# A change to a kernel

A Trainium2 kernel in raw Bass. Each change is traced through the code before it is run; then its result is given, and at the end why.

## The inputs

The reference program's inputs, by name, type and shape:

~~~text
x: float32 [128, 32, 512]
cond_128: float32 [128, 128]
fside_S_0: float32 [32]
L0_cond_weight: float32 [32, 8, 9]
L0_cond_c_weight: float32 [32, 128]
L0_ffn_base_W: float32 [512, 512]
L0_ffn_base_b: float32 [512]
L0_ffn_router_W: float32 [15, 512]
L0_ffn_router_b: float32 [15]
L0_ffn_A: float32 [8, 16, 512]
L0_ffn_B: float32 [8, 512, 16]
L0_ffn_expert_map: int32 [15]
~~~

## The kernel

This version passes the check below. Parts that the changes do not touch are left out, as marked.

~~~python
from contextlib import ExitStack
import concourse.bass as bass
from concourse import mybir
F32 = mybir.dt.float32
BF16 = mybir.dt.bfloat16
F32R = mybir.dt.float32r
I32 = mybir.dt.int32
ALU = mybir.AluOpType
ACT = mybir.ActivationFunctionType
AX_X = mybir.AxisListType.X
P = 128
N, C, L = 128, 32, 512
TAPS, GROUPS, PAD = 9, 4, 4
E, R = 8, 16
ROUTES = 2 * E - 1
TOP = E
LORA_SCALE = 32.0 / 16.0
LOWEST = -3.0e38
CG = C // GROUPS
BP = P // CG
Q = P // CG
TILES = N * C // P
BLK = L // BP
BLKI = BLK + 1
MK = BLK // 2
EDGE = P // 2
START = 4
RUNS = BP // 4
HR = E * R
FRONT = HR + ROUTES + 1
WIDE = FRONT + L
BANK = 512
HALF = L // 2
XRING = 4
URING = 4
UNROLL = 4
WARM_UP, WARM_BETWEEN = 9, 3
W_OWN, W_REACH = (0, 2, 4, 6), (1, 3, 5, 7)
W_SUM, W_QUARTERS = (8, 9, 11, 12), (10, 13)
W_ALL = 14
W_PIECES = (slice(0, 2), slice(2, 4), slice(4, 8), slice(8, 11), slice(11, 14))
def build(nc, x_first, x_units, x_edges, x_rows, conv_w, cond, wide_w, up_w, biases, expert_map, out):
    ctx = ExitStack()
    with ctx:
        def sb(name, shape, dt=F32):
            return ctx.enter_context(nc.sbuf_tensor(name, shape, dt))
        def pb(name, shape):
            return ctx.enter_context(nc.psum_tensor(name, shape, F32))
        def sem(name):
            return ctx.enter_context(nc.semaphore(name))
        conv_sb = sb("conv_sb", [P, W_ALL, P])
        conv_hi = sb("conv_hi", [P, W_ALL, P], F32R)
        conv_lo = sb("conv_lo", [P, W_ALL, P], F32R)
        cond_in_sb = sb("cond_in_sb", [P, N + C + GROUPS])
        cond_t_sb = cond_in_sb[:, 0:N]
        cond_w_in_sb = cond_in_sb[:, N:N + C].rearrange("p (g o) -> p g o", g=GROUPS)
        conv_b_sb = cond_in_sb[:, N + C:]
        cond_w_sb = sb("cond_w_sb", [P, GROUPS, BP, CG])
        cond_sb = sb("cond_sb", [P, GROUPS, N])
        wide_sb = sb("wide_sb", [P, RUNS, WIDE])
        wide_hi = sb("wide_hi", [P, RUNS, WIDE], F32R)
        wide_lo = sb("wide_lo", [P, RUNS, WIDE], F32R)
        biases_sb = sb("biases_sb", [P, L + ROUTES])
        base_b_sb = biases_sb[:, 0:L]
        router_b_sb = biases_sb[:, L:]
        up_sb = sb("up_sb", [P, L])
        up_hi = sb("up_hi", [P, L], F32R)
        up_lo = sb("up_lo", [P, L], F32R)
        map_i = sb("map_i", [P, ROUTES], I32)
        map_f = sb("map_f", [P, ROUTES])
# ... lines 71 to 86 left out
        y_hi = [sb(f"y_hi{i}", [P, RUNS, P], F32R) for i in range(2)]
        y_lo = [sb(f"y_lo{i}", [P, RUNS, P], F32R) for i in range(2)]
        logits = [sb(f"logits{i}", [P, ROUTES]) for i in range(2)]
        minus_best = [sb(f"minus_best{i}", [P, 1]) for i in range(2)]
        top = [sb(f"top{i}", [P, TOP]) for i in range(2)]
        exps = [sb(f"exps{i}", [P, ROUTES]) for i in range(2)]
        total = [sb(f"total{i}", [P, 1]) for i in range(2)]
        inv = [sb(f"inv{i}", [P, 1]) for i in range(2)]
# ... lines 95 to 108 left out
        cond_ps = hwt_bank[:, :].rearrange("p (g n) -> p g n", g=GROUPS)
        conv_w_in = [sem(f"conv_w_in{i}") for i in range(len(W_PIECES))]
        cond_in = sem("cond_in")
        cond_w_ready = sem("cond_w_ready")
        wide_in = [sem(f"wide_in{i}") for i in range(RUNS)]
        up_in = sem("up_in")
        biases_in = sem("biases_in")
        map_in = sem("map_in")
        zeros_ready = sem("zeros_ready")
        conv_hi_ready = sem("conv_hi_ready")
        conv_lo_first = sem("conv_lo_first")
        conv_lo_ready = sem("conv_lo_ready")
        x_loaded = [sem(f"x_loaded{i}") for i in range(START)]
        x_hi_ready = sem("x_hi_ready")
        x_lo_first = sem("x_lo_first")
        x_lo_ready = sem("x_lo_ready")
        cond_summed = sem("cond_summed")
        cond_biased = sem("cond_biased")
# ... lines 127 to 130 left out
        map_ready = sem("map_ready")
# ... lines 132 to 147 left out
        conv_done = sem("conv_done")
        y_rows_ready = sem("y_rows_ready")
        y_ready = sem("y_ready")
        y_hi_ready = sem("y_hi_ready")
        y_lo_first = sem("y_lo_first")
        y_lo_ready = sem("y_lo_ready")
        front_done = sem("front_done")
        linear_done = sem("linear_done")
        logits_ready = sem("logits_ready")
        top_ready = sem("top_ready")
        best_ready = sem("best_ready")
        exps_ready = sem("exps_ready")
        inv_ready = sem("inv_ready")
# ... lines 161 to 171 left out
        def steps_of(eng, step):
            for t in range(UNROLL):
                step(t, t, t // 2, t // 4)
            with eng.Fori(1, TILES // UNROLL - 2) as group:
                for k in range(UNROLL):
                    step(group * UNROLL + k, k, group * (UNROLL // 2) + k // 2, group)
            for t in range(TILES - 2 * UNROLL, TILES + 1):
                step(t, t % UNROLL, t // 2, t // 4)
        def from_tile(t, least):
            return not isinstance(t, int) or t >= least
        def up_to_tile(t, most):
            return not isinstance(t, int) or t <= most
        def x_low(ops, i, ready):
            ops.tensor_tensor(x_lo[i][:, :, :], x_in[i][:, :, :], x_hi[i][:, :, :].bitcast(F32),
                              ALU.subtract).then_inc(ready, 1)
# ... lines 187 to 190 left out
        def sums_of(t, k):
            if isinstance(t, int) and t >= TILES - 2:
                return conv_banks[:, :, :] if t == TILES - 2 else wide_ps[0][:, :, :]
            return wide_ps[k % 2][:, :, :]
# ... lines 195 to 200 left out
        def rest_of(t, k):
            return sums_of(t, k)[:, 0, FRONT + HALF:FRONT + HALF + ROUTES]
        def weight_of(t, k):
            return sums_of(t, k)[:, 0, FRONT + HALF + 2 * E:FRONT + HALF + 2 * E + ROUTES]
        block = ctx.enter_context(nc.Block())
        @block.sync
        def _(sync):
            def load_wide(r):
                sync.dma_start(wide_sb[:, r, :], wide_w[:, r, :]).then_inc(wide_in[r], 16)
            def load_x(i):
                sync.dma_start(x_in[i][:, :, :], x_first[i]).then_inc(x_loaded[i], 16)
            def load_conv(piece):
                own = W_PIECES[piece]
                sync.dma_start(conv_sb[:, own, :], conv_w[:, own, :])\
                    .then_inc(conv_w_in[piece], 16)
            def load_terms(t, i):
                sync.dma_start(terms[i][:, :, :, :], x_units[t - START])\
                    .then_inc(terms_loaded[i], 16)
            def load_edges(p, j):
                sync.dma_start(edges[j][:, :, :, :], x_edges[p - START // 2])\
                    .then_inc(edges_loaded[j], 16)
# ... lines 222 to 230 left out
            load_x(2)
            sync.wait_ge(wide_in[1], 16)
            load_x(3)
            load_terms(START, 0)
            sync.dma_start(biases_sb[:, :], biases.partition_broadcast(P)).then_inc(biases_in, 16)
            sync.wait_ge(wide_in[3], 16)
            load_conv(3)
            load_edges(START // 2, 0)
            load_terms(START + 1, 1)
            sync.dma_start(up_sb[:, :], up_w).then_inc(up_in, 16)
            sync.wait_ge(x_loaded[3], 16)
            sync.dma_start(xr[0][:, :], x_rows[0]).then_inc(xr_loaded[0], 16)
            load_terms(START + 2, 2)
            load_edges(START // 2 + 1, 1)
            sync.dma_start(xr[1][:, :], x_rows[1]).then_inc(xr_loaded[1], 16)
            load_conv(4)
            load_terms(START + 3, 3)
            def step(t, k, p, q):
                if from_tile(t, 2):
                    sync.wait_ge(out_added, t - 1)
                    sync.dma_start(out[t - 2], xr[(k - 2) % XRING][:, :])\
                        .then_inc(stored[(k - 2) % XRING], 16)
                if from_tile(t, 1) and up_to_tile(t, TILES - 2):
                    i = (k + 1) % XRING
                    if from_tile(t, 3):
                        sync.wait_ge(stored[i], (t - 3 - i) * 4 + 16)
                    sync.dma_start(xr[i][:, :], x_rows[t + 1]).then_inc(xr_loaded[i], 16)
                if up_to_tile(t, TILES - 9):
                    sync.wait_ge(terms_lo_ready, t + 1)
                    load_terms(t + 8, k % URING)
                    if k % 2 == 0:
                        sync.wait_ge(edge_lo_ready, p + 1)
                        load_edges(p + 4, k // 2)
# ... lines 264 to 268 left out
            for i in range(XRING):
                sync.wait_ge(stored[i], 16 * (TILES // XRING + (1 if i == last else 0)))
        @block.scalar
        def _(act):
            for piece in range(2):
                own = W_PIECES[piece]
                act.dma_start(conv_sb[:, own, :], conv_w[:, own, :]).then_inc(conv_w_in[piece], 16)
            act.wait_ge(zeros_ready, 1)
            nc.scalar.activation(zero_exp[:, :], zeros[:, 0:1], ACT.Exp)
            act.dma_start(cond_in_sb[:, :], cond).then_inc(cond_in, 16)
            act.dma_start(map_i[:, :], expert_map.partition_broadcast(P)).then_inc(map_in, 16)
            def conv_high(piece):
                own = W_PIECES[piece]
                act.wait_ge(conv_w_in[piece], 16)
                nc.scalar.activation(conv_hi[:, own, :], conv_sb[:, own, :], ACT.Copy)\
                    .then_inc(conv_hi_ready, 1)
            def x_high(i):
                act.wait_ge(x_loaded[i], 16)
                nc.scalar.activation(x_hi[i][:, :, :], x_in[i][:, :, :], ACT.Copy)\
                    .then_inc(x_hi_ready, 1)
            def wide_high(runs):
                for r in runs:
                    act.wait_ge(wide_in[r], 16)
                    nc.scalar.activation(wide_hi[:, r, :], wide_sb[:, r, :], ACT.Copy)\
                        .then_inc(wide_hi_ready, 1)
            def exponentials(t, k):
                act.wait_ge(best_ready, t + 1)
                nc.scalar.activation(exps[k % 2][:, :], logits[k % 2][:, :], ACT.Exp,
                                     bias=minus_best[k % 2][:, 0:1],
                                     accum_out=total[k % 2][:, :]).then_inc(exps_ready, 1)
            def odd_up(t, i):
                act.wait_ge(terms_loaded[i], (t - START - i) * (16 // URING) + 16)
                if from_tile(t, START + 1):
                    act.wait_ge(differences_ready, t - START)
                nc.scalar.copy(odd_ps, terms[i][:, 1, :, :]).then_inc(odd_ready, 1)
# ... lines 304 to 315 left out
            def y_high(t, k):
                act.wait_ge(y_ready, t + 1)
                if from_tile(t, 2):
                    act.wait_ge(linear_done, t - 1)
                nc.scalar.activation(y_hi[k % 2][:, :, :], y[k % 2][:, :, :], ACT.Copy)\
                    .then_inc(y_hi_ready, 1)
            def hw_high(t, k):
                if from_tile(t, 2):
                    act.wait_ge(out_done, t - 1)
                act.wait_ge(hwt_done, t + 1)
                nc.scalar.activation(hw_hi[k % 2][:, :], hwt_of(t), ACT.Copy)\
                    .then_inc(hw_hi_ready, 1)
            conv_high(0)
            x_high(0)
            wide_high(range(1))
            conv_high(1)
            x_high(1)
            wide_high(range(1, RUNS - 1))
            y_high(0, 0)
            wide_high(range(RUNS - 1, RUNS))
            conv_high(2)
            x_high(2)
            x_high(3)
            odd_up(START, 0)
            y_high(1, 1)
            exponentials(0, 0)
            terms_high(START, 0)
            conv_high(3)
            edge_high(START // 2, 0)
            act.wait_ge(up_in, 16)
            nc.scalar.activation(up_hi[:, :], up_sb[:, :], ACT.Copy, scale=LORA_SCALE)\
                .then_inc(up_hi_ready, 1)
            def step(t, k, p, q):
                if from_tile(t, 1) and up_to_tile(t, TILES - 2):
                    y_high(t + 1, k + 1)
                if isinstance(t, int) and t == TILES - 1:
                    exponentials(t, k)
                    hw_high(t - 1, k - 1)
                    return
                if from_tile(t, 1):
                    hw_high(t - 1, k - 1)
                if from_tile(t, 1) and up_to_tile(t, TILES - 1):
                    exponentials(t, k)
                if from_tile(t, 1) and up_to_tile(t, TILES - 5):
                    terms_high(t + 4, k)
                    if k % 2 == 0:
                        edge_high(p + 2, k // 2)
                if up_to_tile(t, TILES - 6):
                    odd_up(t + 5, (k + 1) % URING)
                if isinstance(t, int) and t == 1:
                    conv_high(4)
# ... lines 367 to 371 left out
        def _(pool):
# ... lines 373 to 382 left out
            def conv_low_later(piece):
                pool.wait_ge(conv_hi_ready, piece + 1)
                conv_low(nc.gpsimd, piece, conv_lo_ready)
            def x_low_later(i):
                pool.wait_ge(x_hi_ready, i + 1)
                x_low(nc.gpsimd, i, x_lo_ready)
            conv_low_later(1)
            x_low_later(1)
            pool.wait_ge(map_in, 16)
            nc.gpsimd.tensor_copy(map_f[:, :], map_i[:, :]).then_inc(map_ready, 1)
            conv_low_later(2)
            x_low_later(2)
            x_low_later(3)
            def bias_rows(t, k):
                pool.wait_ge(xr_loaded[k], (t - k) * 4 + 16)
                nc.gpsimd.tensor_tensor(xr[k][:, :], xr[k][:, :], base_b_sb[:, :], ALU.add)\
                    .then_inc(xr_biased, 1)
            def terms_low(t, i):
                pool.wait_ge(terms_hi_ready, t - START + 1)
                nc.gpsimd.tensor_tensor(terms_lo[i % 2][:, :, :, :], terms[i][:, :, :, :],
                                        terms_hi[i % 2][:, :, :, :].bitcast(F32), ALU.subtract)\
                    .then_inc(terms_lo_ready, 1)
            def edge(p, j):
                pool.wait_ge(edges_loaded[j], (p - START // 2 - j) * 8 + 16)
                nc.gpsimd.tensor_tensor(edges[j][:, 0, :, :], edges[j][:, 0, :, :],
                                        edges[j][:, 1, :, :], ALU.subtract).then_inc(edge_ready, 1)
            def edge_low(p, j):
                pool.wait_ge(edge_hi_ready, p - START // 2 + 1)
                nc.gpsimd.tensor_tensor(edge_lo[:, :, :], edges[j][:, 0, :, :],
                                        edge_hi[:, :, :].bitcast(F32), ALU.subtract)\
                    .then_inc(edge_lo_ready, 1)
            def y_low(t, k, tiles=1):
                pool.wait_ge(y_hi_ready, t + 1)
                nc.gpsimd.tensor_tensor(y_lo[k % 2][:, :, :], y[k % 2][:, :, :],
                                        y_hi[k % 2][:, :, :].bitcast(F32), ALU.subtract)\
                    .then_inc(y_lo_ready, tiles)
            y_low(1, 1, 2)
            edge(START // 2, 0)
            conv_low_later(3)
            def step(t, k, p, q):
                if isinstance(t, int) and t == 0:
                    terms_low(t + 4, k)
                    edge_low(p + 2, k // 2)
                    pool.wait_ge(biases_in, 16)
                    bias_rows(t, k)
                    return
                if isinstance(t, int) and t == 1:
                    y_low(t + 1, k + 1)
                    bias_rows(t, k)
                else:
                    if up_to_tile(t, TILES - 1):
                        bias_rows(t, k)
                    if up_to_tile(t, TILES - 2):
                        y_low(t + 1, k + 1)
                if up_to_tile(t, TILES - 5):
                    terms_low(t + 4, k)
                    if k % 2 == 0:
                        edge_low(p + 2, k // 2)
                    elif up_to_tile(t, TILES - 7):
                        edge(p + 3, 1 - k // 2)
                if isinstance(t, int) and t == 1:
                    conv_low_later(4)
            steps_of(pool, step)
        @block.tensor
        def _(pe):
            def keep_warm(bank, count):
                for n in range(count):
                    nc.tensor.matmul(bank, zeros[:, 0:P], zeros[:, :], start=True, stop=True)
            X_HIGH, X_W_REST, X_REST = (conv_hi, x_hi), (conv_lo, x_hi), (conv_hi, x_lo)
            def conv_first(t, products=(X_HIGH, X_W_REST, X_REST)):
                for w, a in products:
                    for j, blocks in ((W_OWN[t], t % 2), (W_REACH[t], 1 - t % 2)):
                        mm = nc.tensor.matmul(first_ps[:, t % 2, :, :], w[:, j, :],
                                              a[t][:, :, blocks:blocks + BLK],
                                              start=w is conv_hi and a is x_hi and j == W_OWN[t],
                                              stop=a is x_lo and j == W_REACH[t])
                return mm
            def conv_first_late(t):
                pe.wait_ge(x_lo_ready, t)
                pe.wait_ge(conv_lo_ready, 2)
                pe.wait_ge(y_rows_ready, t - 1)
                conv_first(t).then_inc(conv_done, 1)
            def conv(t, g, p):
                h = g % 2
                pe.wait_ge(terms_lo_ready, t - START + 1)
# ... lines 468 to 483 left out
            FRONT_BANK, NEXT_BANK = 0, 1
            HIGH, W_REST, Y_REST = (y_hi, wide_hi), (y_hi, wide_lo), (y_lo, wide_hi)
            def linear(t, k, runs, banks=(FRONT_BANK, NEXT_BANK),
                       products=(HIGH, W_REST, Y_REST), last=(RUNS - 1, Y_REST)):
                for r in runs:
                    for product in products:
                        a, w = product
                        for b in banks:
                            columns = (0, FRONT + HALF) if b == FRONT_BANK else (FRONT + HALF, WIDE)
                            mm = nc.tensor.matmul(
                                sums_of(t, k)[:, b, 0:columns[1] - columns[0]], a[k % 2][:, r, :],
                                w[:, r, columns[0]:columns[1]],
                                start=r == 0 and product is HIGH,
                                stop=r == last[0] and product is last[1])
                return mm
            def cond_sums(groups):
                for g in groups:
                    mm = nc.tensor.matmul(cond_ps[:, g, :],
                                          cond_w_sb[:, g, :, :].rearrange("p r o -> p (r o)"),
                                          cond_t_sb[:, :], start=True, stop=True)
                mm.then_inc(cond_summed, 1)
# ... lines 505 to 529 left out
            for t in range(2):
# ... lines 531 to 540 left out
                else:
                    pe.wait_ge(conv_lo_ready, 1)
                    conv_first(t, (X_W_REST,))
                    pe.wait_ge(x_lo_ready, 1)
                conv_first(t, (X_REST,)).then_inc(conv_done, 1)
            pe.wait_ge(cond_biased, 1)
            cond_sums(range(2, GROUPS))
            keep_warm(wide_ps[1][:, 1, :], WARM_BETWEEN)
            def first_step():
                runs = range(RUNS)
                pe.wait_ge(y_hi_ready, 1)
                for r in runs:
                    pe.wait_ge(wide_hi_ready, r + 1)
                    linear(0, 0, (r,), products=(HIGH,))
                for r in runs[:RUNS // 2]:
                    pe.wait_ge(wide_lo_ready, r + 1)
                    linear(0, 0, (r,), products=(W_REST,))
                pe.wait_ge(y_lo_first, 1)
                linear(0, 0, runs, products=(Y_REST,), last=(RUNS - 1, W_REST))
                pe.wait_ge(wide_lo_ready, RUNS)
                for bank, done in ((FRONT_BANK, front_done), (NEXT_BANK, linear_done)):
                    linear(0, 0, runs[RUNS // 2:], (bank,), (W_REST,), (RUNS - 1, W_REST))\
                        .then_inc(done, 1)
                conv_first_late(2)
                conv_first_late(3)
            def last_steps(t, k):
                if t == TILES - 2:
                    pe.wait_ge(y_lo_ready, t + 1)
                    pe.wait_ge(y_rows_ready, TILES)
                    linear(t, k, range(RUNS), (FRONT_BANK,)).then_inc(front_done, 1)
                    turn_hw(t - 1, k - 1)
                    linear(t, k, range(2), (NEXT_BANK,))
                    pe.wait_ge(y_lo_ready, t + 2)
                    pe.wait_ge(out_added, t - 1)
                    linear(t + 1, k + 1, range(RUNS), (FRONT_BANK,)).then_inc(front_done, 1)
                    up(t - 1, k - 1)
                    linear(t, k, range(2, RUNS), (NEXT_BANK,)).then_inc(linear_done, 1)
                elif t == TILES - 1:
                    turn_hw(t - 1, k - 1)
                    linear(t, k, range(RUNS), (NEXT_BANK,)).then_inc(linear_done, 1)
                    turn_hw(t, k)
                    up(t - 1, k - 1)
                else:
                    up(t - 1, k - 1, ((FRONT_BANK,), (NEXT_BANK,)))
            def step(t, k, p, q):
                runs = range(RUNS)
                if isinstance(t, int) and t >= TILES - 2:
                    return last_steps(t, k)
                if isinstance(t, int) and t == 0:
                    first_step()
                else:
                    pe.wait_ge(y_lo_ready, t + 1)
                    if from_tile(t, 2):
                        pe.wait_ge(out_added, t - 1)
                    linear(t, k, runs, (FRONT_BANK,)).then_inc(front_done, 1)
                    turn_hw(t - 1, k - 1)
                    linear(t, k, runs[:3], (NEXT_BANK,))
                    up(t - 1, k - 1)
                    linear(t, k, runs[3:], (NEXT_BANK,)).then_inc(linear_done, 1)
                if from_tile(t, 1) and up_to_tile(t, TILES - 4):
                    conv(t + 3, (k + 3) % GROUPS, p + 2)
            steps_of(pe, step)
        @block.vector
        def _(dve):
            def add_out(t, k):
                dve.wait_ge(xr_biased, t + 1)
                dve.wait_ge(out_done, t + 1)
                rows = xr[k][:, :].rearrange("p (b n) -> p b n", b=2)
                nc.vector.tensor_tensor(rows, linear_sums(t, k), rows, ALU.add)\
                    .then_inc(out_added, 1)
            def condition_first(t):
                dve.wait_ge(conv_done, t + 1)
                c = cond_sb[:, t, 0:Q]
                nc.vector.tensor_tensor(
                    y_rows[t % 2][:, :, :, :],
                    first_ps[:, t % 2, :, :].rearrange("p n (k a) -> p n a k", a=2),
                    c.unsqueeze(2).unsqueeze(3).to_broadcast([P, Q, 2, MK]), ALU.add)\
                    .then_inc(y_rows_ready, 1)
            def condition(t, g, q):
                h = g % 2
                shared, other = 1 - h, h
                rows = y_rows[h]
                reached = slice(EDGE, P) if h == 0 else slice(0, EDGE)
                dve.wait_ge(conv_done, t + 1)
                c = cond_sb[:, g, bass.ds(q * Q, Q)]
                nc.vector.tensor_tensor(rows[:, :, shared, :], conv_ps[:, h, 0, :, :],
                                        c.unsqueeze(2).to_broadcast([P, Q, MK]), ALU.add)\
                    .then_inc(common_ready, 1)
                dve.wait_ge(common_ready, t - START + 1)
                nc.vector.tensor_tensor(rows[:, :, other, :], conv_ps[:, h, 1, :, :],
                                        rows[:, :, shared, :], ALU.add).then_inc(own_ready, 1)
                dve.wait_ge(own_ready, t - START + 1)
                nc.vector.tensor_tensor(rows[reached, :, shared, :], edge_ps[reached],
                                        rows[reached, :, shared, :], ALU.add)\
                    .then_inc(y_rows_ready, 1)
            def difference(t, i):
                dve.wait_ge(odd_ready, t - START + 1)
                nc.vector.tensor_tensor(terms[i][:, 0, :, :], terms[i][:, 0, :, :], odd_ps,
                                        ALU.subtract).then_inc(differences_ready, 1)
            def choose(t, k):
                i = k % 2
                dve.wait_ge(front_done, t + 1)
                nc.vector.tensor_tensor(logits[i][:, :], sums_of(t, k)[:, 0, HR:HR + ROUTES],
                                        router_b_sb[:, :], ALU.add).then_inc(logits_ready, 1)
                dve.wait_ge(logits_ready, t + 1)
                nc.vector.tensor_reduce(minus_best[i][:, :], logits[i][:, :], AX_X, ALU.max,
                                        negate=True).then_inc(best_ready, 1)
                nc.vector.max(top[i][:, :], logits[i][:, :]).then_inc(top_ready, 1)
            def mark(t, k):
                i = k % 2
                if not from_tile(t, 1):
                    dve.wait_ge(top_ready, 1)
                nc.vector.match_replace(rest_of(t, k), top[i][:, :], logits[i][:, :], LOWEST)\
                    .then_inc(rest_ready, 1)
            def weigh(t, k):
                i = k % 2
                dve.wait_ge(exps_ready, t + 1)
                nc.vector.reciprocal(inv[i][:, :], total[i][:, :]).then_inc(inv_ready, 1)
                dve.wait_ge(rest_ready, t + 1)
                nc.vector.scalar_tensor_tensor(out=weight_of(t, k), in0=rest_of(t, k),
                                               scalar=LOWEST, in1=exps[i][:, :],
                                               op0=ALU.is_equal, op1=ALU.mult)\
                    .then_inc(weight_ready, 1)
                dve.wait_ge(weight_ready, t + 1)
                nc.vector.tensor_tensor(spread[i][:, :, :], is_expert[:, :, :],
                                        weight_of(t, k).unsqueeze(1).to_broadcast([P, E, ROUTES]),
                                        ALU.mult).then_inc(spread_ready, 1)
                dve.wait_ge(spread_ready, t + 1)
                nc.vector.tensor_reduce(expert_w[i][:, :], spread[i][:, :, :], AX_X, ALU.add)\
                    .then_inc(expert_w_ready, 1)
                if from_tile(t, 2):
                    dve.wait_ge(hwt_done, t - 1)
                dve.wait_ge(inv_ready, t + 1)
                dve.wait_ge(expert_w_ready, t + 1)
                nc.vector.scalar_tensor_tensor(
                    out=hw[i][:, :].rearrange("p (e r) -> p e r", e=E),
                    in0=sums_of(t, k)[:, 0, 0:HR].rearrange("p (e r) -> p e r", e=E),
                    scalar=inv[i][:, 0:1],
                    in1=expert_w[i][:, :].unsqueeze(2).to_broadcast([P, E, R]),
                    op0=ALU.mult, op1=ALU.mult).then_inc(hw_ready, 1)
            def turn(t, k):
                dve.wait_ge(y_rows_ready, t + 1)
                if from_tile(t, 2):
                    dve.wait_ge(y_lo_ready, t - 1)
                nc.vector.transpose(
                    y[k % 2][:, :, :].rearrange("p r (n o) -> p n r o", n=Q),
                    y_rows[k % 2][:, :, :, :].rearrange("p n a k -> p n (a k)"))\
                    .then_inc(y_ready, 1)
            def hw_low(t, k):
                if from_tile(t, 1) and up_to_tile(t, TILES - 2):
                    dve.wait_ge(top_ready, t + 2)
                dve.wait_ge(hw_hi_ready, t + 1)
                if from_tile(t, 2):
                    dve.wait_ge(out_done, t - 1)
                nc.vector.tensor_tensor(hw_lo[k % 2][:, :], hwt_of(t),
                                        hw_hi[k % 2][:, :].bitcast(F32), ALU.subtract)\
                    .then_inc(hw_lo_ready, 1)
# ... lines 698 to 701 left out
            def wide_low(r):
                dve.wait_ge(wide_hi_ready, r + 1)
                nc.vector.tensor_tensor(wide_lo[:, r, :], wide_sb[:, r, :],
                                        wide_hi[:, r, :].bitcast(F32), ALU.subtract)\
                    .then_inc(wide_lo_ready, 1)
            def bias_condition(n):
                groups = slice(2 * n, 2 * n + 2)
                dve.wait_ge(cond_summed, n + 1)
                nc.vector.tensor_tensor(
                    cond_sb[:, groups, :], cond_ps[:, groups, :],
                    conv_b_sb[:, groups].unsqueeze(2).to_broadcast([P, 2, N]), ALU.add)\
                    .then_inc(cond_biased, 1)
                dve.wait_ge(cond_biased, n + 1)
            wide_low(0)
            dve.wait_ge(map_ready, 1)
            for e in range(E):
                nc.vector.tensor_scalar(is_expert[:, e, :], map_f[:, :], float(e), None,
                                        ALU.is_equal).then_inc(is_expert_ready, 1)
            bias_condition(0)
            condition_first(0)
            turn(0, 0)
            wide_low(1)
            dve.wait_ge(y_hi_ready, 1)
            nc.vector.tensor_tensor(y_lo[0][:, :, :], y[0][:, :, :],
                                    y_hi[0][:, :, :].bitcast(F32), ALU.subtract)\
                .then_inc(y_lo_first, 1)
            wide_low(2)
            wide_low(3)
            condition_first(1)
            turn(1, 1)
            bias_condition(1)
            difference(START, 0)
            dve.wait_ge(biases_in, 16)
            choose(0, 0)
            mark(0, 0)
            dve.wait_ge(is_expert_ready, E)
            weigh(0, 0)
            def step(t, k, p, q):
                if isinstance(t, int) and t < START - 2:
                    condition_first(t + 2)
                elif up_to_tile(t, TILES - 3):
                    condition(t + 2, (k + 2) % GROUPS, q + (k + 2) // GROUPS)
                if up_to_tile(t, TILES - 3):
                    turn(t + 2, k + 2)
                if isinstance(t, int) and t == 0:
                    dve.wait_ge(up_hi_ready, 1)
                    nc.vector.scalar_tensor_tensor(out=up_lo[:, :], in0=up_sb[:, :],
                                                   scalar=LORA_SCALE,
                                                   in1=up_hi[:, :].bitcast(F32), op0=ALU.mult,
                                                   op1=ALU.subtract).then_inc(up_lo_ready, 1)
                    return hw_low(0, 0)
                if isinstance(t, int) and t == 1:
                    add_out(0, 0)
                if up_to_tile(t, TILES - 5):
                    difference(t + 4, k)
                if up_to_tile(t, TILES - 1):
                    choose(t, k)
                if isinstance(t, int) and t == TILES - 1:
                    add_out(t - 2, (k - 2) % UNROLL)
                    dve.wait_ge(top_ready, t + 1)
                    mark(t, k)
                    weigh(t, k)
                    hw_low(t - 1, k - 1)
                    return
                if from_tile(t, 2):
                    hw_low(t - 1, k - 1)
                if isinstance(t, int) and t == 1:
                    dve.wait_ge(top_ready, t + 1)
                if up_to_tile(t, TILES - 1):
                    mark(t, k)
                    weigh(t, k)
                if from_tile(t, 2) and up_to_tile(t, TILES - 3):
                    add_out(t - 1, (k - 1) % UNROLL)
            steps_of(dve, step)
            add_out(TILES - 2, (TILES - 2) % UNROLL)
            dve.wait_ge(xr_biased, TILES)
# ... lines 778 to 782 left out
def kernel(x, cond_128, fside_S_0, L0_cond_weight, L0_cond_c_weight, L0_ffn_base_W, L0_ffn_base_b,
# ... lines 784 to 826 left out
    given = {
# ... lines 828 to 830 left out
        "x_rows": x.reshape(N // Q, Q, GROUPS, CG, L).transpose(0, 2, 1, 3, 4).reshape(TILES, P, L),
        "conv_w": conv.reshape(W_ALL, P, P).transpose(1, 0, 2),
        "cond": np.concatenate([np.asarray(cond_128).T, np.asarray(L0_cond_c_weight).T,
                                np.tile(np.asarray(fside_S_0).reshape(GROUPS, CG).T, (BP, 1))],
                               axis=1),
        "wide_w": np.concatenate(columns, axis=2),
        "up_w": np.asarray(L0_ffn_B).transpose(0, 2, 1).reshape(E * R, L),
        "biases": np.concatenate([L0_ffn_base_b, L0_ffn_router_b]),
        "expert_map": L0_ffn_expert_map,
    }
    nc = bacc.Bacc("TRN2", target_bir_lowering=False, num_devices=1)
    arrays, args = {}, []
    for name, a in given.items():
        a = np.ascontiguousarray(a)
        arrays[name] = a
        args.append(nc.dram_tensor(name, a.shape, mybir.dt.from_np(a.dtype),
                                   kind="ExternalInput").ap())
    out = nc.dram_tensor("out", (TILES, P, L), F32, kind="ExternalOutput").ap()
# ... lines 849 to 853 left out
~~~

## The check

Each version is built for the chip and then run in the instruction-level simulator with its race detector on. The run must end, and the outputs must be finite and agree with the reference within bounds. A version can fail by a data race, a semaphore race, a deadlock, NaN or inf, wrong values, a read of memory that it has not written, or a refusal by the build. The simulator fills memory that was never written with NaN and refuses most reads of bytes that still belong to an earlier tile.

## Change 1, to the kernel above

~~~diff
--- before.py
+++ after.py
@@ -34,12 +34,12 @@
 XRING = 4
 URING = 4
 UNROLL = 4
-WARM_UP, WARM_BETWEEN = 9, 3
+WARM_UP, WARM_BETWEEN = 9, 2
 W_OWN, W_REACH = (0, 2, 4, 6), (1, 3, 5, 7)
 W_SUM, W_QUARTERS = (8, 9, 11, 12), (10, 13)
 W_ALL = 14
 W_PIECES = (slice(0, 2), slice(2, 4), slice(4, 8), slice(8, 11), slice(11, 14))
-def build(nc, x_first, x_units, x_edges, x_rows, conv_w, cond, wide_w, up_w, biases, expert_map, out):
+def build(nc, x_first, x_units, x_edges, x_rows, conv_w, cond, wide_w, up_w, base_b, expert_map, out):
     ctx = ExitStack()
     with ctx:
         def sb(name, shape, dt=F32):
@@ -51,18 +51,17 @@
         conv_sb = sb("conv_sb", [P, W_ALL, P])
         conv_hi = sb("conv_hi", [P, W_ALL, P], F32R)
         conv_lo = sb("conv_lo", [P, W_ALL, P], F32R)
-        cond_in_sb = sb("cond_in_sb", [P, N + C + GROUPS])
+        cond_in_sb = sb("cond_in_sb", [P, N + C + GROUPS + ROUTES])
         cond_t_sb = cond_in_sb[:, 0:N]
         cond_w_in_sb = cond_in_sb[:, N:N + C].rearrange("p (g o) -> p g o", g=GROUPS)
-        conv_b_sb = cond_in_sb[:, N + C:]
+        conv_b_sb = cond_in_sb[:, N + C:N + C + GROUPS]
+        router_b_sb = cond_in_sb[:, N + C + GROUPS:]
         cond_w_sb = sb("cond_w_sb", [P, GROUPS, BP, CG])
         cond_sb = sb("cond_sb", [P, GROUPS, N])
         wide_sb = sb("wide_sb", [P, RUNS, WIDE])
         wide_hi = sb("wide_hi", [P, RUNS, WIDE], F32R)
         wide_lo = sb("wide_lo", [P, RUNS, WIDE], F32R)
-        biases_sb = sb("biases_sb", [P, L + ROUTES])
-        base_b_sb = biases_sb[:, 0:L]
-        router_b_sb = biases_sb[:, L:]
+        base_b_sb = sb("base_b_sb", [P, L])
         up_sb = sb("up_sb", [P, L])
         up_hi = sb("up_hi", [P, L], F32R)
         up_lo = sb("up_lo", [P, L], F32R)
@@ -112,7 +111,7 @@
         cond_w_ready = sem("cond_w_ready")
         wide_in = [sem(f"wide_in{i}") for i in range(RUNS)]
         up_in = sem("up_in")
-        biases_in = sem("biases_in")
+        base_b_in = sem("base_b_in")
         map_in = sem("map_in")
         zeros_ready = sem("zeros_ready")
         conv_hi_ready = sem("conv_hi_ready")
@@ -232,12 +231,12 @@
             sync.wait_ge(wide_in[1], 16)
             load_x(3)
             load_terms(START, 0)
-            sync.dma_start(biases_sb[:, :], biases.partition_broadcast(P)).then_inc(biases_in, 16)
             sync.wait_ge(wide_in[3], 16)
             load_conv(3)
             load_edges(START // 2, 0)
             load_terms(START + 1, 1)
             sync.dma_start(up_sb[:, :], up_w).then_inc(up_in, 16)
+            sync.dma_start(base_b_sb[:, :], base_b.partition_broadcast(P)).then_inc(base_b_in, 16)
             sync.wait_ge(x_loaded[3], 16)
             sync.dma_start(xr[0][:, :], x_rows[0]).then_inc(xr_loaded[0], 16)
             load_terms(START + 2, 2)
@@ -270,12 +269,14 @@
                 sync.wait_ge(stored[i], 16 * (TILES // XRING + (1 if i == last else 0)))
         @block.scalar
         def _(act):
-            for piece in range(2):
+            def load_conv(piece):
                 own = W_PIECES[piece]
                 act.dma_start(conv_sb[:, own, :], conv_w[:, own, :]).then_inc(conv_w_in[piece], 16)
+            load_conv(0)
+            act.dma_start(cond_in_sb[:, :], cond).then_inc(cond_in, 16)
+            load_conv(1)
             act.wait_ge(zeros_ready, 1)
             nc.scalar.activation(zero_exp[:, :], zeros[:, 0:1], ACT.Exp)
-            act.dma_start(cond_in_sb[:, :], cond).then_inc(cond_in, 16)
             act.dma_start(map_i[:, :], expert_map.partition_broadcast(P)).then_inc(map_in, 16)
             def conv_high(piece):
                 own = W_PIECES[piece]
@@ -291,7 +292,15 @@
                     act.wait_ge(wide_in[r], 16)
                     nc.scalar.activation(wide_hi[:, r, :], wide_sb[:, r, :], ACT.Copy)\
                         .then_inc(wide_hi_ready, 1)
+            def bias_condition(n):
+                act.wait_ge(cond_summed, n + 1)
+                for g in range(2 * n, 2 * n + 2):
+                    nc.scalar.activation(cond_sb[:, g, :], cond_ps[:, g, :], ACT.Identity,
+                                         bias=conv_b_sb[:, g:g + 1]).then_inc(cond_biased, 1)
             def exponentials(t, k):
+                act.wait_ge(top_ready, t + 1)
+                nc.scalar.activation(minus_best[k % 2][:, :], top[k % 2][:, 0:1], ACT.Copy,
+                                     scale=-1.0).then_inc(best_ready, 1)
                 act.wait_ge(best_ready, t + 1)
                 nc.scalar.activation(exps[k % 2][:, :], logits[k % 2][:, :], ACT.Exp,
                                      bias=minus_best[k % 2][:, 0:1],
@@ -330,12 +339,14 @@
             wide_high(range(1))
             conv_high(1)
             x_high(1)
-            wide_high(range(1, RUNS - 1))
+            bias_condition(0)
+            wide_high(range(1, 2))
             y_high(0, 0)
-            wide_high(range(RUNS - 1, RUNS))
+            wide_high(range(2, RUNS))
             conv_high(2)
             x_high(2)
             x_high(3)
+            bias_condition(1)
             odd_up(START, 0)
             y_high(1, 1)
             exponentials(0, 0)
@@ -346,13 +357,15 @@
             nc.scalar.activation(up_hi[:, :], up_sb[:, :], ACT.Copy, scale=LORA_SCALE)\
                 .then_inc(up_hi_ready, 1)
             def step(t, k, p, q):
+                if isinstance(t, int) and t == 1:
+                    hw_high(0, 0)
                 if from_tile(t, 1) and up_to_tile(t, TILES - 2):
                     y_high(t + 1, k + 1)
                 if isinstance(t, int) and t == TILES - 1:
                     exponentials(t, k)
                     hw_high(t - 1, k - 1)
                     return
-                if from_tile(t, 1):
+                if from_tile(t, 2):
                     hw_high(t - 1, k - 1)
                 if from_tile(t, 1) and up_to_tile(t, TILES - 1):
                     exponentials(t, k)
@@ -388,8 +401,6 @@
                 x_low(nc.gpsimd, i, x_lo_ready)
             conv_low_later(1)
             x_low_later(1)
-            pool.wait_ge(map_in, 16)
-            nc.gpsimd.tensor_copy(map_f[:, :], map_i[:, :]).then_inc(map_ready, 1)
             conv_low_later(2)
             x_low_later(2)
             x_low_later(3)
@@ -416,32 +427,33 @@
                 nc.gpsimd.tensor_tensor(y_lo[k % 2][:, :, :], y[k % 2][:, :, :],
                                         y_hi[k % 2][:, :, :].bitcast(F32), ALU.subtract)\
                     .then_inc(y_lo_ready, tiles)
-            y_low(1, 1, 2)
             edge(START // 2, 0)
             conv_low_later(3)
             def step(t, k, p, q):
                 if isinstance(t, int) and t == 0:
                     terms_low(t + 4, k)
                     edge_low(p + 2, k // 2)
-                    pool.wait_ge(biases_in, 16)
+                    y_low(t + 2, k + 2, 3)
+                    pool.wait_ge(base_b_in, 16)
                     bias_rows(t, k)
                     return
                 if isinstance(t, int) and t == 1:
+                    bias_rows(t, k)
+                    edge(p + 3, 1 - k // 2)
+                    terms_low(t + 4, k)
+                    y_low(t + 2, k + 2)
+                    conv_low_later(4)
+                    return
+                if up_to_tile(t, TILES - 1):
+                    bias_rows(t, k)
+                if from_tile(t, 3) and up_to_tile(t, TILES - 2):
                     y_low(t + 1, k + 1)
-                    bias_rows(t, k)
-                else:
-                    if up_to_tile(t, TILES - 1):
-                        bias_rows(t, k)
-                    if up_to_tile(t, TILES - 2):
-                        y_low(t + 1, k + 1)
                 if up_to_tile(t, TILES - 5):
                     terms_low(t + 4, k)
                     if k % 2 == 0:
                         edge_low(p + 2, k // 2)
                     elif up_to_tile(t, TILES - 7):
                         edge(p + 3, 1 - k // 2)
-                if isinstance(t, int) and t == 1:
-                    conv_low_later(4)
             steps_of(pool, step)
         @block.tensor
         def _(pe):
@@ -458,10 +470,14 @@
                                               stop=a is x_lo and j == W_REACH[t])
                 return mm
             def conv_first_late(t):
+                pe.wait_ge(y_rows_ready, t - 1)
+                pe.wait_ge(conv_hi_ready, 3)
+                pe.wait_ge(x_hi_ready, t + 1)
+                conv_first(t, (X_HIGH,))
+                pe.wait_ge(conv_lo_ready, 2)
+                conv_first(t, (X_W_REST,))
                 pe.wait_ge(x_lo_ready, t)
-                pe.wait_ge(conv_lo_ready, 2)
-                pe.wait_ge(y_rows_ready, t - 1)
-                conv_first(t).then_inc(conv_done, 1)
+                conv_first(t, (X_REST,)).then_inc(conv_done, 1)
             def conv(t, g, p):
                 h = g % 2
                 pe.wait_ge(terms_lo_ready, t - START + 1)
@@ -543,7 +559,7 @@
                     conv_first(t, (X_W_REST,))
                     pe.wait_ge(x_lo_ready, 1)
                 conv_first(t, (X_REST,)).then_inc(conv_done, 1)
-            pe.wait_ge(cond_biased, 1)
+            pe.wait_ge(cond_biased, 2)
             cond_sums(range(2, GROUPS))
             keep_warm(wide_ps[1][:, 1, :], WARM_BETWEEN)
             def first_step():
@@ -562,7 +578,18 @@
                     linear(0, 0, runs[RUNS // 2:], (bank,), (W_REST,), (RUNS - 1, W_REST))\
                         .then_inc(done, 1)
                 conv_first_late(2)
+            def second_step():
+                runs = range(RUNS)
+                pe.wait_ge(y_hi_ready, 2)
+                linear(1, 1, runs, (FRONT_BANK,), (HIGH,))
+                linear(1, 1, runs, (FRONT_BANK,), (W_REST,))
+                pe.wait_ge(y_lo_first, 2)
+                linear(1, 1, runs, (FRONT_BANK,), (Y_REST,)).then_inc(front_done, 1)
                 conv_first_late(3)
+                turn_hw(0, 0)
+                linear(1, 1, runs[:3], (NEXT_BANK,))
+                up(0, 0)
+                linear(1, 1, runs[3:], (NEXT_BANK,)).then_inc(linear_done, 1)
             def last_steps(t, k):
                 if t == TILES - 2:
                     pe.wait_ge(y_lo_ready, t + 1)
@@ -588,6 +615,8 @@
                     return last_steps(t, k)
                 if isinstance(t, int) and t == 0:
                     first_step()
+                elif isinstance(t, int) and t == 1:
+                    second_step()
                 else:
                     pe.wait_ge(y_lo_ready, t + 1)
                     if from_tile(t, 2):
@@ -643,24 +672,20 @@
                 nc.vector.tensor_tensor(logits[i][:, :], sums_of(t, k)[:, 0, HR:HR + ROUTES],
                                         router_b_sb[:, :], ALU.add).then_inc(logits_ready, 1)
                 dve.wait_ge(logits_ready, t + 1)
-                nc.vector.tensor_reduce(minus_best[i][:, :], logits[i][:, :], AX_X, ALU.max,
-                                        negate=True).then_inc(best_ready, 1)
                 nc.vector.max(top[i][:, :], logits[i][:, :]).then_inc(top_ready, 1)
             def mark(t, k):
                 i = k % 2
-                if not from_tile(t, 1):
-                    dve.wait_ge(top_ready, 1)
                 nc.vector.match_replace(rest_of(t, k), top[i][:, :], logits[i][:, :], LOWEST)\
                     .then_inc(rest_ready, 1)
             def weigh(t, k):
                 i = k % 2
                 dve.wait_ge(exps_ready, t + 1)
-                nc.vector.reciprocal(inv[i][:, :], total[i][:, :]).then_inc(inv_ready, 1)
                 dve.wait_ge(rest_ready, t + 1)
                 nc.vector.scalar_tensor_tensor(out=weight_of(t, k), in0=rest_of(t, k),
                                                scalar=LOWEST, in1=exps[i][:, :],
                                                op0=ALU.is_equal, op1=ALU.mult)\
                     .then_inc(weight_ready, 1)
+                nc.vector.reciprocal(inv[i][:, :], total[i][:, :]).then_inc(inv_ready, 1)
                 dve.wait_ge(weight_ready, t + 1)
                 nc.vector.tensor_tensor(spread[i][:, :, :], is_expert[:, :, :],
                                         weight_of(t, k).unsqueeze(1).to_broadcast([P, E, ROUTES]),
@@ -680,15 +705,16 @@
                     op0=ALU.mult, op1=ALU.mult).then_inc(hw_ready, 1)
             def turn(t, k):
                 dve.wait_ge(y_rows_ready, t + 1)
-                if from_tile(t, 2):
+                if isinstance(t, int) and t < 4:
+                    if t >= 2:
+                        dve.wait_ge(y_hi_ready, t - 1)
+                else:
                     dve.wait_ge(y_lo_ready, t - 1)
                 nc.vector.transpose(
                     y[k % 2][:, :, :].rearrange("p r (n o) -> p n r o", n=Q),
                     y_rows[k % 2][:, :, :, :].rearrange("p n a k -> p n (a k)"))\
                     .then_inc(y_ready, 1)
             def hw_low(t, k):
-                if from_tile(t, 1) and up_to_tile(t, TILES - 2):
-                    dve.wait_ge(top_ready, t + 2)
                 dve.wait_ge(hw_hi_ready, t + 1)
                 if from_tile(t, 2):
                     dve.wait_ge(out_done, t - 1)
@@ -704,74 +730,77 @@
                 nc.vector.tensor_tensor(wide_lo[:, r, :], wide_sb[:, r, :],
                                         wide_hi[:, r, :].bitcast(F32), ALU.subtract)\
                     .then_inc(wide_lo_ready, 1)
-            def bias_condition(n):
-                groups = slice(2 * n, 2 * n + 2)
-                dve.wait_ge(cond_summed, n + 1)
-                nc.vector.tensor_tensor(
-                    cond_sb[:, groups, :], cond_ps[:, groups, :],
-                    conv_b_sb[:, groups].unsqueeze(2).to_broadcast([P, 2, N]), ALU.add)\
-                    .then_inc(cond_biased, 1)
-                dve.wait_ge(cond_biased, n + 1)
+            def y_low(t, k):
+                dve.wait_ge(y_hi_ready, t + 1)
+                nc.vector.tensor_tensor(y_lo[k][:, :, :], y[k][:, :, :],
+                                        y_hi[k][:, :, :].bitcast(F32), ALU.subtract)\
+                    .then_inc(y_lo_first, 1)
             wide_low(0)
+            dve.wait_ge(cond_biased, 2)
+            condition_first(0)
+            turn(0, 0)
+            wide_low(1)
+            y_low(0, 0)
+            wide_low(2)
+            wide_low(3)
+            condition_first(1)
+            turn(1, 1)
+            dve.wait_ge(map_in, 16)
+            nc.vector.tensor_copy(map_f[:, :], map_i[:, :]).then_inc(map_ready, 1)
             dve.wait_ge(map_ready, 1)
             for e in range(E):
                 nc.vector.tensor_scalar(is_expert[:, e, :], map_f[:, :], float(e), None,
                                         ALU.is_equal).then_inc(is_expert_ready, 1)
-            bias_condition(0)
-            condition_first(0)
-            turn(0, 0)
-            wide_low(1)
-            dve.wait_ge(y_hi_ready, 1)
-            nc.vector.tensor_tensor(y_lo[0][:, :, :], y[0][:, :, :],
-                                    y_hi[0][:, :, :].bitcast(F32), ALU.subtract)\
-                .then_inc(y_lo_first, 1)
-            wide_low(2)
-            wide_low(3)
-            condition_first(1)
-            turn(1, 1)
-            bias_condition(1)
+            choose(0, 0)
             difference(START, 0)
-            dve.wait_ge(biases_in, 16)
-            choose(0, 0)
+            dve.wait_ge(top_ready, 1)
             mark(0, 0)
+            y_low(1, 1)
             dve.wait_ge(is_expert_ready, E)
             weigh(0, 0)
+            dve.wait_ge(cond_biased, GROUPS)
             def step(t, k, p, q):
-                if isinstance(t, int) and t < START - 2:
-                    condition_first(t + 2)
-                elif up_to_tile(t, TILES - 3):
-                    condition(t + 2, (k + 2) % GROUPS, q + (k + 2) // GROUPS)
-                if up_to_tile(t, TILES - 3):
-                    turn(t + 2, k + 2)
                 if isinstance(t, int) and t == 0:
+                    condition_first(2)
+                    turn(2, 2)
+                    choose(1, 1)
                     dve.wait_ge(up_hi_ready, 1)
                     nc.vector.scalar_tensor_tensor(out=up_lo[:, :], in0=up_sb[:, :],
                                                    scalar=LORA_SCALE,
                                                    in1=up_hi[:, :].bitcast(F32), op0=ALU.mult,
                                                    op1=ALU.subtract).then_inc(up_lo_ready, 1)
-                    return hw_low(0, 0)
+                    dve.wait_ge(top_ready, 2)
+                    mark(1, 1)
+                    hw_low(0, 0)
+                    weigh(1, 1)
+                    return
                 if isinstance(t, int) and t == 1:
                     add_out(0, 0)
-                if up_to_tile(t, TILES - 5):
-                    difference(t + 4, k)
-                if up_to_tile(t, TILES - 1):
+                    condition_first(3)
+                    turn(3, 3)
+                    difference(START + 1, 1)
+                    return
+                if up_to_tile(t, TILES - 3):
+                    condition(t + 2, (k + 2) % GROUPS, q + (k + 2) // GROUPS)
+                    turn(t + 2, k + 2)
+                if isinstance(t, int) and t == TILES - 1:
                     choose(t, k)
-                if isinstance(t, int) and t == TILES - 1:
                     add_out(t - 2, (k - 2) % UNROLL)
                     dve.wait_ge(top_ready, t + 1)
                     mark(t, k)
                     weigh(t, k)
                     hw_low(t - 1, k - 1)
                     return
-                if from_tile(t, 2):
+                if up_to_tile(t, TILES - 2):
                     hw_low(t - 1, k - 1)
-                if isinstance(t, int) and t == 1:
+                    choose(t, k)
+                    if up_to_tile(t, TILES - 5):
+                        difference(t + 4, k)
                     dve.wait_ge(top_ready, t + 1)
-                if up_to_tile(t, TILES - 1):
+                    if up_to_tile(t, TILES - 3):
+                        add_out(t - 1, (k - 1) % UNROLL)
                     mark(t, k)
                     weigh(t, k)
-                if from_tile(t, 2) and up_to_tile(t, TILES - 3):
-                    add_out(t - 1, (k - 1) % UNROLL)
             steps_of(dve, step)
             add_out(TILES - 2, (TILES - 2) % UNROLL)
             dve.wait_ge(xr_biased, TILES)
@@ -831,11 +860,12 @@
         "x_rows": x.reshape(N // Q, Q, GROUPS, CG, L).transpose(0, 2, 1, 3, 4).reshape(TILES, P, L),
         "conv_w": conv.reshape(W_ALL, P, P).transpose(1, 0, 2),
         "cond": np.concatenate([np.asarray(cond_128).T, np.asarray(L0_cond_c_weight).T,
-                                np.tile(np.asarray(fside_S_0).reshape(GROUPS, CG).T, (BP, 1))],
+                                np.tile(np.asarray(fside_S_0).reshape(GROUPS, CG).T, (BP, 1)),
+                                np.tile(np.asarray(L0_ffn_router_b), (P, 1))],
                                axis=1),
         "wide_w": np.concatenate(columns, axis=2),
         "up_w": np.asarray(L0_ffn_B).transpose(0, 2, 1).reshape(E * R, L),
-        "biases": np.concatenate([L0_ffn_base_b, L0_ffn_router_b]),
+        "base_b": np.asarray(L0_ffn_base_b),
         "expert_map": L0_ffn_expert_map,
     }
     nc = bacc.Bacc("TRN2", target_bir_lowering=False, num_devices=1)
~~~

### Trace

1. The diff, hunk by hunk.
 - `WARM_BETWEEN` goes 3→2; the `biases` input becomes `base_b`.
 - `router_b_sb` moves into `cond_in_sb`; `base_b_sb` gets its own buffer; `biases_in` becomes `base_b_in`.
 - sync: the base-bias DMA is issued later.
 - act: `cond_in_sb` is loaded between conv pieces 0 and 1. `bias_condition` arrives from the vector queue with one `cond_biased` per group. `exponentials` now writes `minus_best` from `top`. `hw_high(0, 0)` leads step 1.
 - pool: the map copy and `y_low(1, 1, 2)` go; step 0 runs `y_low(t + 2, k + 2, 3)`, step 1 `y_low(t + 2, k + 2)`.
 - PE: `conv_first_late` is split by product, `cond_biased` is awaited at 2, and `second_step` is new.
 - vector: the reduce in `choose` goes; waits in `mark`, `turn` and `hw_low` change; `y_low`, the map copy and a reordered `step` are new.
 - host: the arrays `cond` and `base_b`.

2. New names. The width of `cond_in_sb` is N+C+GROUPS+15, and the host concatenates 128, 32, 4 and 15 columns, so the slices match. Is `router_b_sb` read before it lands? `choose(0, 0)` follows `dve.wait_ge(cond_biased, 2)`, which follows ACT's `act.wait_ge(cond_summed, n + 1)`, which follows PE's matmul on `cond_t_sb` from the same DMA. PE's own wait on `cond_in` is in unseen lines. `base_b_sb` is read only after `pool.wait_ge(base_b_in, 16)`.

3. `bias_condition` on ACT. It reads `cond_ps` in PSUM with a `[P, 1]` bias from SBUF, which ScalarE supports. It adds 2 per call, 4 in all. PE waits for 2 before `cond_sums(range(2, GROUPS))`, so ACT's read of groups 0–1 has completed before PE writes that bank again. Groups 0 and 1 are used after `cond_biased` 2, groups 2 and 3 after `cond_biased, GROUPS`. Can the early ACT wait close a cycle? PE's tile-1 path needs `conv_lo_ready` 1 and `x_lo_ready` 1, and those come from `conv_high(1)` and `x_high(1)`, both ahead of `bias_condition(0)` on ACT. No cycle in the printed lines.

4. `exponentials`. The VectorE `max` fills eight values, of which `top[:, 0:1]` is the largest; Copy with scale -1 gives its negative. The Trainium skill (PSUM and VectorE pages) does not state the order of those eight, so the largest-first reading rests on the instruction's meaning. The same-engine read of `minus_best` is covered by `act.wait_ge(best_ready, t + 1)`. Could DVE overwrite `top[0]` or `logits[0]` while ACT reads? `choose(2, ...)` comes after `weigh(0, 0)`, which waits `exps_ready` 1, so ACT has finished tile 0. For tile 1, `weigh(1, 1)` waits 2 before `choose(3, ...)`.

5. The `y` ring at the start. DVE `y_low(0, 0)` and `y_low(1, 1)` bring `y_lo_first` to 2. `turn(2, 2)` waits `y_hi_ready` 1 and `turn(3, 3)` waits 2, which settles ACT's reads of `y[0]` and `y[1]`; DVE's own reads are earlier on its strictly FIFO queue, and `y_lo_first` 1 and 2 were awaited by PE before the `front_done` that `choose` waits on. Pool's first increment is 3 after `y_hi_ready` 3, then 4 after tile 3. `turn(4)` wants `y_lo_ready` 3 and `turn(5)` wants 4, which are exactly those. Does pool overwrite `y_lo[0]` under PE? `y_high(2)` waits `linear_done` 1 and pool waits for that `y_high`, so PE's tile 0 is done.

6. First trips, for a hang.
 - PE `first_step` needs `y_hi_ready` 1, `wide_lo_ready` 4 and `y_lo_first` 1; DVE gives these before `choose(0, 0)`.
 - DVE `choose(0, 0)` and `difference(START, 0)` need `front_done` 1 and `odd_ready` 1; ACT issues `odd_up(START, 0)` before `exponentials(0, 0)`.
 - PE `second_step` needs `y_lo_first` 2, given before `weigh(0, 0)`. It then reaches `conv_first_late(3)`, with `y_rows_ready` 2 and `x_lo_ready` 3 available.
 - DVE step 0 stops at `hw_low(0, 0)` for `hw_hi_ready` 1, which ACT's leading `hw_high(0, 0)` gives after PE's `turn_hw(0, 0)`. `weigh(1, 1)` follows, with `exps_ready` 2 from ACT step 1. These complete.

7. A middle trip, t=10. DVE runs `condition(12)`, `turn(12)`, `hw_low(9)`, `choose(10)`, `difference(14)`, `add_out(9)`, `mark(10)`, `weigh(10)`. `hw_low(9)` needs `hw_hi_ready` 10; ACT reaches `hw_high(9)` before `exponentials(10)`, and PE issues `turn_hw(9)` after `front_done` 11 without needing `choose(10)`. `add_out(9)` needs PE's `up(9)`, issued with `hw_lo` 9 already made. No cycle.

8. The end. TILES = 128·32/128 = 32, and `steps_of` ends `for t in range(TILES - 2 * UNROLL, TILES + 1)`, so t takes 24 through 32. Which calls now make `hw_low`?
 - t=30: `if up_to_tile(t, TILES - 2): hw_low(t - 1, k - 1)` gives tile 29.
 - t=31: the `t == TILES - 1` branch gives tile 30 and returns.
 - t=32: `up_to_tile(32, 29)` is false, `t == TILES - 1` is false, `up_to_tile(32, 30)` is false. Nothing is issued.

9. Before the change, t=32 reached `if from_tile(t, 2): hw_low(t - 1, k - 1)`, so tile 31's low part was made there. After the loop the printed DVE lines are `add_out(TILES - 2, ...)` and `dve.wait_ge(xr_biased, TILES)`; the lines behind them are unseen but untouched, and the old t=32 trip already supplied tile 31. Thus `hw_lo_ready` receives tiles 0 through 30: 31 increments instead of 32.

10. Who consumes number 32? PE's `last_steps` still has, at t=32, `up(t - 1, k - 1, ((FRONT_BANK,), (NEXT_BANK,)))`, which multiplies tile 31's rows. ACT at t=32 still runs `hw_high(31, ...)`, so the high half is made. The body of `up` is left out; `hw_lo_ready` is the one signal that orders DVE's `hw_lo` write before PE's read. A wait for 32 there never passes. PE then never signals the last out, DVE's final add waits on it, and sync's store loop waits on that: all queues stop. If `up` had no such wait, PE would multiply tile 29's `hw_lo[1]` for tile 31, giving small wrong values; that is the less likely reading.

11. Remaining places. `add_out` counts: 0 at t=1, 1–28 at t=2–29, 29 at t=31, 30 after the loop, so `out_added` is intact. `conv_first_late` keeps `start` on X_HIGH with the own weights and `stop` on X_REST. The `map_f` copy on DVE is followed by `dve.wait_ge(map_ready, 1)`.

12. Weighing. The start-up rework holds on the printed lines. The missing `hw_low(31)` occurs on every schedule, so the forecast is a hang at the last tile's up-projection, with wrong values as the fallback if the unseen `up` does not wait.

Verdict before the run: it deadlocks (chance of passing: 4 in 100).

### Result

The version deadlocked.

~~~text
DeadlockException: Deadlock detected!
simulate(): machine quiescent with 15 timeline(s) still parked — deadlock:
  The program has branches, so an instruction said to be still to come may never run.
  Core 0: PE is stuck at I-1569 (Matmult, kernel.py:539): hw_lo_ready (Sem178) is 31 and must be >= 32. Everything found on this core that adds to it has run; DVE I-2180 (TensorTensor, kernel.py:721) is the last in program order.
  Core 0: PL is stuck at I-2203 (EventSemaphore, just after kernel.py:409): barrier_Pool_Activation_PE_DVE_SP_gather (Sem96) is 0 and must be >= 4. SP I-2200 (Drain) would add 1, but comes 4 instructions after I-252, where SP is stuck; 3 more instructions would add to it.
  Core 0: ACT is stuck at I-591 (DMACopy, kernel.py:383): out_added (Sem181) is 31 and must be >= 33. DVE I-2186 (TensorTensor, kernel.py:810) would add 1, but DVE i
~~~

## Trying a fix

Steps 8 to 10 found this fault. PE's `Matmult` wants `hw_lo_ready` 32 and sees 31, with DVE I-2180 the last adder: `hw_low` for tile 31 is never issued. ACT's `out_added` 31 of 33 follows from it; the message is cut there.

~~~diff
--- before.py
+++ after.py
@@ -792,6 +792,6 @@
                     hw_low(t - 1, k - 1)
                     return
+                hw_low(t - 1, k - 1)
                 if up_to_tile(t, TILES - 2):
-                    hw_low(t - 1, k - 1)
                     choose(t, k)
                     if up_to_tile(t, TILES - 5):
~~~

At t=32 DVE now issues `hw_low(31, -1)`, whose `k % 2` is 1, so `hw_lo_ready` reaches 32. Its waits, `hw_hi_ready` 32 and `out_done` 30, are met without `add_out(30)`, as before change 1. Tiles 1 to 30 keep their order, and t=31 returns earlier. The remaining risk is a final value comparison that the deadlock hid; the rest of the run had already gone through without a reported race, so passing is likely. Chance of passing: 93 in 100.

The patched version passed the check.

The run confirms that `hw_low` for tile 31 was the missing call; it also tested the last `up`, add and stores, which the deadlock had cut off and the forecast did not name as a risk. The patch cures the fault, adds no needless order and gives up nothing of the change. That the `out_added` shortfall follows was a guess at left-out lines, which the pass supports. The patched version was not run on a chip.

## Why change 1 failed

The rule that decides the case is that a wait above everything that can still be added never passes. It comes from the message and the code. In the passing kernel `if from_tile(t, 2): hw_low(t - 1, k - 1)` had no upper limit, so the extra trip at t=`TILES` supplied the last low half. A chip would hang too (not run): the Trainium skill's page on debugging hangs lists unsatisfiable semaphore waits as a cause.

The trace in hindsight. The forecast was right, by the true cause. Steps 8 and 9 decided it, and their count holds.

Step 6 is false in one place: after naming "`y_hi_ready` 1, `wide_lo_ready` 4 and `y_lo_first` 1" it says "DVE gives these". `y_hi_ready` comes from ACT's `y_high(0, 0)`; the other two are DVE's. The conclusion stands.

Step 10 rested on the left-out `up` and final DVE lines; the message settles that PE waits for 32, which removes its wrong-values fallback. Step 4 took `top` to hold its largest value first. The patched version passed with that reading, but the pass alone does not prove it, since `inv` divides out a shift shared by all of a row's exponentials. Steps 6 and 7 leaned on the left-out `turn_hw`; the count that `hw_lo_ready` reached shows that the first and middle trips did complete.

To carry over. When a software-pipelined `step` is split into special and general branches, list the calls made at the extra drain trip (here t = `TILES`) and compare each producer's total with its consumer's last wait.
